# A change to a kernel

A Trainium2 kernel in raw Bass. Each change is traced through the code before it is run; then its result is given, and at the end why.

## The inputs

From the reference program:

~~~python
kernel_name = 'mk_xattn_ffn_d1_seqx_r8_09ea27'
~~~

The reference program's inputs, by name, type and shape:

~~~text
x: float32 [16, 64, 256]
ctx_2048: float32 [16, 64, 256]
L0_xattn_w: float32 [256]
L0_xattn_u: float32 [256]
L0_ffn_gate_w: float32 [256, 32]
L0_ffn_w_gate: float32 [32, 256, 96]
L0_ffn_w_up: float32 [32, 256, 96]
L0_ffn_w_down: float32 [32, 96, 256]
~~~

## The kernel

This version passes the check below. Parts that the changes do not touch are left out, as marked.

~~~python
from contextlib import ExitStack
import concourse.bass as bass
from concourse import mybir
F32 = mybir.dt.float32
F32R = mybir.dt.float32r
BF16 = mybir.dt.bfloat16
ALU = mybir.AluOpType
ACT = mybir.ActivationFunctionType
AX = mybir.AxisListType
P = 128
TOP = 8
EPS = 1e-5
LIMIT = 60.0
class Chain:
    def __init__(self, engine, sem):
        self.engine, self.sem, self.count, self.turn = engine, sem, 0, None
    def add(self, instruction):
        self.count += 1
        instruction.then_inc(self.sem, 1)
        return self.count if self.turn is None else self.turn * self.per_turn + self.count
    def wait(self, value):
        self.engine.wait_ge(self.sem, value)
    def link(self, instruction):
        self.wait(self.add(instruction))
    def enter(self, turn, per_turn):
        self.turn, self.per_turn, self.entered = turn, per_turn, self.count
    def leave(self, turns):
        assert self.count - self.entered == self.per_turn, (self.count - self.entered, self.per_turn)
        self.count += (turns - 1) * self.per_turn
        self.turn = None
class Unit:
    def __init__(self, n, tile, tiles, slot, norms, capped):
        self.n, self.tile, self.tiles, self.slot = n, tile, tiles, slot
        self.first_norm, self.second_norm = norms or (None, None)
        self.capped = capped
def program(nc, x, ctx_in, decay, bonus, gate_w, w_gate, w_up, w_down, out):
    NB, S, C = x.shape
    E, _, INTER = w_gate.shape
    T = NB * S
    TILES = T // P
    HALF = T // 2
    HT = TILES // 2
    KT = C // P
    BPT = P // S
    NT = 2
    CAP = 2 * (T * TOP // E)
    FT = E * INTER // P
    EG = 4
    GT = EG * INTER // P
    GF = EG * INTER
    QI = P // EG
    GROUPS = E // EG
    assert GT * P == GF and GT * QI == INTER and CAP >= HALF and KT == 2 and GROUPS % 2 == 0
    PART = KT * GF
    assert PART == GT * C
# ... lines 56 to 61 left out
    with ExitStack() as stack:
        def sb(name, shape, dt=F32):
            return stack.enter_context(nc.sbuf_tensor(name, shape, dt))
        def sem(name):
            return stack.enter_context(nc.semaphore(name))
# ... lines 67 to 80 left out
        gain = sb("gain", [P, KT])
        factors = [sb(f"factors{i}", [P, n * BPT * KT, S]) for i, n in enumerate((NT, 1))]
        gate_sb = sb("gate_sb", [P, KT, E])
        gate_hi = sb("gate_hi", [P, KT, E], F32R)
        gate_lo = sb("gate_lo", [P, KT, E], F32R)
        x_sb = sb("x_sb", [P, TILES, C])
        ctx_sb = sb("ctx_sb", [P, HT, C])
        ctx_tile = sb("ctx_tile", [P, 1, C])
        x1 = sb("x1", [P, TILES, C])
        h_hi = sb("h_hi", [P, KT, T], F32R)
        h_lo = sb("h_lo", [P, KT, T], F32R)
        route = sb("route", [3 * E, T], BF16)
        counts = sb("counts", [P, E])
        def sets(name, shape, dt=F32):
            return [sb(f"{name}{i}", shape(n), dt) for i, n in enumerate((NT, NT, 1))]
        PAIRS = BPT * KT
        stats, mv = sets("stats", lambda n: [P, n, 6]), sets("mv", lambda n: [P, n, 2])
        var, rstd = sets("var", lambda n: [P, n]), sets("rstd", lambda n: [P, n])
        neg_mean, offset = sets("neg_mean", lambda n: [P, n]), sets("offset", lambda n: [P, n])
        normed = sets("normed", lambda n: [P, n, C])
        keys = sets("keys", lambda n: [P, n * PAIRS, S])
        state = sets("state", lambda n: [P, 2, n * PAIRS, S])
        inv = sets("inv", lambda n: [P, n * PAIRS, S])
        mixed = sets("mixed", lambda n: [P, KT * n * P])
        def route_sets(name, shape, dt=F32):
            return [sb(f"{name}{i}", shape(n), dt) for i, n in enumerate((HT, 1))]
        replaced = route_sets("replaced", lambda n: [P, n, E])
        first_rest = sb("first_rest", [P, HT, E])
        rank = sb("rank", [P, 1, E])
        top, neg_max = route_sets("top", lambda n: [P, n, TOP]), route_sets("neg_max", lambda n: [P, n])
        top_sum = route_sets("top_sum", lambda n: [P, 2, n])
        mask = route_sets("mask", lambda n: [P, n, E], BF16)
        parts = route_sets("parts", lambda n: [P, n, 3 * E], BF16)
        tile_hi = sb("tile_hi", [P, KT, P], F32R)
        tile_lo = sb("tile_lo", [P, KT, P], F32R)
        raw = [sb(f"raw{i}", [P, 3, PART]) for i in range(2)]
# ... lines 117 to 124 left out
        bank = [stack.enter_context(nc.psum_tensor(f"bank{i}", [P, 512], F32)) for i in range(8)]
        y_ps, w_ps = bank[0:2], bank[4]
        ring = (bank[2], bank[3], bank[6])
        def g_ps(k):
            return ring[2 * k % 3]
        def u_ps(k):
            return ring[(2 * k + 1) % 3]
        k_ps = [bank[0], bank[2], bank[5]]
        mixed_ps = k_ps
# ... lines 134 to 138 left out
        def pairs(ps, n):
            return ps[:, 0:n * PAIRS * S].rearrange("p (b s) -> p b s", s=S)
        den_ps = [pairs(ps, n) for ps, n in zip(k_ps, (NT, NT, 1))]
        num_ps = [pairs(ps, n) for ps, n in zip(v_ps, (NT, NT, 1))]
        wts = [ps.rearrange("p (n e) -> p n e", e=E) for ps in logits_ps]
        rest = [first_rest, bank[7][:, 448:448 + E].rearrange("p (n e) -> p n e", e=E)]
# ... lines 145 to 156 left out
        k_normed, k_turned, v_turned = sem("k_normed"), sem("k_turned"), sem("v_turned")
        weights_ready, keys_ready, den_ready, inv_ready = sem("weights_ready"), sem("keys_ready"), sem("den_ready"), sem("inv_ready")
        mixed_ready, mixed_turned = sem("mixed_ready"), sem("mixed_turned")
        h_normed, h_turned, h_hi_ready, h_lo_ready = sem("h_normed"), sem("h_turned"), sem("h_hi_ready"), sem("h_lo_ready")
        logits_ready, max_ready, expd_ready = sem("logits_ready"), sem("max_ready"), sem("expd_ready")
        mask_ready, ranks_ready, parts_ready, parts_turned, route_ready = sem("mask_ready"), sem("ranks_ready"), sem("parts_ready"), sem("parts_turned"), sem("route_ready")
# ... lines 163 to 169 left out
        LATER = HT
        def later(n):
            return Unit(n, n + 2, 1, 2, (n * 2, n * 2 + 1), True)
# ... lines 173 to 175 left out
        def later_routed(n):
            return Unit(n - 1, n + 2, 1, 1, None, True)
        ROUTED = 1 + LATER
        TURNS = GROUPS // 2
        STEPS = GROUPS * GT
        TURN_STEPS = 2 * GT
        def raw_parts(slot, part):
            r = raw[slot][:, part, :]
            if part < 2:
                return r.rearrange("p (k m j) -> p k j m", k=KT, j=GT)
            return r
        def split_view(w, slot, part):
            v = w[slot][:, part, :]
            if part < 2:
                return v.rearrange("p (k j m) -> p k j m", k=KT, j=GT)
            return v
        def up_weight(w, slot, part, k, j):
            at = k * GF + j * P
            return w[slot][:, part, at:at + P]
        def down_weight(w, slot, j, m):
            return w[slot][:, 2, j * C:(j + 1) * C].rearrange("p (c k) -> p k c", k=KT)[:, m, :]
        block = stack.enter_context(nc.Block())
        @block.sync
        def _(sp):
            sp.dma_start(x_sb[:, 0:1, :], xt[:, 0:1, :]).then_inc(x_landed[0], 16)
            sp.dma_start(x_sb[:, NT:2 * NT, :], xt[:, NT:2 * NT, :]).then_inc(x_landed[1], 16)
            sp.dma_start(ctx_sb[:, NT:2 * NT, :], ct[:, NT:2 * NT, :]).then_inc(ctx_landed[1], 16)
            sp.dma_start(x_sb[:, HT:, :], xt[:, HT:, :]).then_inc(x_landed[2], 16)
            def load(slot, group):
                experts = bass.ds(group * EG, EG)
                for part, w in ((0, wg_dram), (1, wu_dram)):
                    sp.dma_start(raw[slot][:, part, :].rearrange("p (k e i) -> p k e i", k=KT, e=EG),
                                 w[:, :, experts, :]).then_inc(raw_landed[slot], 16)
                sp.dma_start(raw[slot][:, 2:3, :], wd_dram[:, bass.ds(group, 1), :]).then_inc(raw_landed[slot], 16)
            sp.dma_start(ctx_tile[:], ct[:, HT:HT + 1, :]).then_inc(tile_landed, 16)
            load(0, 0)
            load(1, 1)
            def load_context(n):
                sp.wait_ge(v_turned, n)
                sp.dma_start(ctx_tile[:], ct[:, bass.ds(n + 2, 1), :]).then_inc(tile_landed, 16)
            def reload(half, slot, it, group):
                done = it * 6 + (half * GROUPS + slot + 1) * 3
                sp.wait_ge(w_hi_ready, done)
                sp.wait_ge(w_lo_ready, done)
                load(slot, group)
            for half in range(2):
# ... lines 222 to 229 left out
            for quarter in range(4):
                sp.wait_ge(out_ready, quarter + 1)
                tiles = slice(quarter * NT, (quarter + 1) * NT)
                sp.dma_start(ot[:, tiles, :], x1[:, tiles, :]).then_inc(out_stored, 16)
            sp.wait_ge(out_stored, 64)
        @block.gpsimd
        def _(pool):
# ... lines 237 to 254 left out
            def split_low(slot, part, group):
                pool.wait_ge(w_hi_ready, group * 3 + part + 1)
                if not isinstance(group, int) or group >= 2:
                    pool.wait_ge(down_done, (group - 1) * GT + 2)
                pool.tensor_tensor(split_view(wlo, slot, part), raw_parts(slot, part),
                                   split_view(whi, slot, part).bitcast(F32), ALU.subtract).then_inc(w_lo_ready, 1)
            pool.wait_ge(consts_ready, 2)
            def power(u, norm):
                pool.wait_ge(var_ready, norm + 1)
                if u.slot == 2 and u is not early:
                    if norm is u.first_norm:
                        pool.wait_ge(h_normed, u.n)
                    else:
                        pool.wait_ge(k_normed, u.n + 1)
                chain.link(pool.tensor_tensor(rstd[u.slot][:], var[u.slot][:], neg_half[:, 0:u.tiles], ALU.pow))
                pool.tensor_tensor(offset[u.slot][:], neg_mean[u.slot][:], rstd[u.slot][:], ALU.mult).then_inc(rstd_ready, 1)
            def keep_low(u):
                pool.wait_ge(h_lo_ready, u.n + 1)
                pool.tensor_copy(h_lo[:, :, bass.ds(u.tile * P, P)], tile_lo[:].bitcast(F32)).then_inc(h_lo_kept, 1)
            for u in (*first_units, early):
                power(u, u.first_norm)
# ... lines 276 to 280 left out
            def product_low(n, k):
                pool.wait_ge(t_hi_ready, n + 2)
                pool.wait_ge(down_done, n + 1)
                pool.tensor_tensor(t_lo[k % 2][:], t_sb[:], t_hi[k % 2][:].bitcast(F32), ALU.subtract).then_inc(t_lo_ready, 1)
            def turn(half, it, front, back, final=False):
                for k in range(TURN_STEPS):
                    if not final or k < TURN_STEPS - 1:
                        product_low(it * TURN_STEPS + (half * STEPS + k), k)
                    if front and k == 0:
                        power(front, front.first_norm)
                    if front and k == 5:
                        power(front, front.second_norm)
                    ahead = k // GT + 1
                    if ahead == 1 or not final:
                        split_low(ahead % 2, k % GT, it * 2 + (half * GROUPS + ahead))
                    if back and k == 0:
                        keep_low(back)
            with pool.Fori(0, TURNS - 1) as it:
                chain.enter(it, 2)
# ... lines 300 to 306 left out
        def _(act):
            act.dma_start(x_sb[:, 1:NT, :], xt[:, 1:NT, :]).then_inc(x_landed[0], 16)
            act.dma_start(decay_sb[:], decay.rearrange("(p k) -> p k", k=KT)).then_inc(small_landed, 16)
            act.dma_start(bonus_sb[:], bonus.rearrange("(p k) -> p k", k=KT)).then_inc(small_landed, 16)
# ... lines 311 to 315 left out
            def decay_factors():
                act.wait_ge(small_landed, 32)
                act.wait_ge(zeroed, 1)
                for n, table in zip((NT, 1), factors):
                    for k in range(KT):
                        rows = table[:, k * n * BPT:(k + 1) * n * BPT, 1:]
                        nc.scalar.activation(rows, rows, ACT.Exp, bias=decay_sb[:, k:k + 1]).then_inc(factors_ready, 1)
                act.wait_ge(shift_ready, 1)
                nc.scalar.activation(gain[:], near[:], ACT.Exp).then_inc(factors_ready, 1)
            def exps(u):
                act.wait_ge(k_turned if u.slot < 2 else v_turned, u.n + 1)
                per = u.tiles * BPT
                for to in (keys[u.slot], den_ps[u.slot]):
                    for k in range(KT):
                        rows = slice(k * per, (k + 1) * per)
                        last = nc.scalar.activation(to[:, rows, :], den_ps[u.slot][:, rows, :], ACT.Exp, bias=shift[:, k:k + 1])
                    if to is keys[u.slot]:
                        last.then_inc(weights_ready, 1)
                last.then_inc(keys_ready, 1)
            def norm_apply(u, src, ready, norm):
                act.wait_ge(rstd_ready, norm + 1)
                for t in range(u.tiles):
                    tile = u.tile + t
                    last = nc.scalar.activation(normed[u.slot][:, t, :], src[:, bass.ds(tile, 1), :] if u.slot == 2 else src[:, tile, :],
                                                ACT.Identity, bias=offset[u.slot][:, t:t + 1], scale=rstd[u.slot][:, t:t + 1])
                last.then_inc(ready, 1)
            def norm_x(u):
                act.wait_ge(x_landed[u.slot], 32 if u.slot == 0 else 16)
                norm_apply(u, x_sb, k_normed, u.first_norm)
            def norm_h(u):
                norm_apply(u, x1, h_normed, u.second_norm)
            def invert():
                for u in first_units:
                    act.wait_ge(den_ready, u.n + 1)
                    chain.link(nc.scalar.activation(inv[u.slot][:], den_ps[u.slot], ACT.Ln))
                    nc.scalar.activation(inv[u.slot][:], inv[u.slot][:], ACT.Exp, scale=-1.0).then_inc(inv_ready, 1)
            def spread_experts():
                act.wait_ge(consts_ready, 2)
                nc.scalar.activation(spread[:], expert3[:, :, None].to_broadcast([3 * E, E, QI]), ACT.Copy).then_inc(tables_ready, 1)
            def take_h(u):
                act.wait_ge(h_turned, u.n + 1)
                cols = u.tiles * P
                fr = h_ps[u.slot][:, 0:KT * cols].rearrange("p (k t) -> p k t", k=KT)
                if u.slot < 2:
                    at = u.tile * P
                    nc.scalar.activation(h_hi[:, :, at:at + cols], fr, ACT.Copy).then_inc(h_hi_ready, 1)
                else:
                    nc.scalar.activation(tile_hi[:], fr, ACT.Copy).then_inc(h_hi_ready, 1)
                    act.wait_ge(h_hi_ready, u.n + 1)
                    nc.scalar.activation(h_hi[:, :, bass.ds(u.tile * P, P)], tile_hi[:].bitcast(F32), ACT.Copy)
            def route_exps(u):
                act.wait_ge(max_ready, u.n + 1)
                for t in range(u.tiles):
                    at = wts[u.slot][:, t, :]
                    last = nc.scalar.activation(at, at, ACT.Exp, bias=neg_max[u.slot][:, t:t + 1])
                last.then_inc(expd_ready, 1)
            def take_route(u):
                act.wait_ge(parts_turned, u.n + 1)
                cols = u.tiles * P
                fr = parts_ps[u.slot][0:3 * E, 0:cols]
                nc.scalar.activation(route[:, bass.ds(u.tile * P, cols)], fr, ACT.Copy).then_inc(route_ready, 1)
            def fetch_silu(n):
                act.wait_ge(silu_fetched, n + 1)
                nc.scalar.activation(table_out[:], table_in[:], ACT.Silu).then_inc(silu_fetched, 1)
            def split_high(slot, part, group):
                act.wait_ge(raw_landed[slot], group * 24 + (48 - slot * 24))
                if not isinstance(group, int) or group >= 2:
                    act.wait_ge(down_done, (group - 1) * GT + 2)
                nc.scalar.activation(split_view(whi, slot, part), raw_parts(slot, part), ACT.Copy).then_inc(w_hi_ready, 1)
# ... lines 385 to 388 left out
            for u in first_units:
                exps(u)
            norm_x(early)
            act.wait_ge(gate_landed, 16)
            nc.scalar.activation(gate_hi[:], gate_sb[:], ACT.Copy).then_inc(gate_hi_ready, 1)
            for part in range(3):
                split_high(0, part, 0)
            exps(early)
            invert()
            spread_experts()
            for u in first_units:
                norm_h(u)
            for u in first_units:
                take_h(u)
            route_exps(first_routed)
            def step(n, k, between=None):
                act.wait_ge(g_ready, n + 1)
                act.wait_ge(t1_ready, n + 1)
                nc.scalar.activation(s_sb[:], g_ps(k)[:], ACT.Silu).then_inc(s_ready, 1)
                if between:
                    between()
                act.wait_ge(t_ready, n + 2)
                act.wait_ge(down_done, n + 1)
                nc.scalar.activation(t_hi[k % 2][:], t_sb[:], ACT.Copy).then_inc(t_hi_ready, 1)
            def turn(half, it, front, back, routed, first_turn=False, final=False):
                def all_exps():
                    if back:
                        route_exps(routed)
                    if front:
                        exps(front)
                    fetch_silu(it * 2)
                beside = {2: all_exps}
                if first_turn:
                    beside[0] = lambda: (take_route(first_routed), norm_h(early))
                    beside[1] = lambda: take_h(back)
                if half == 0 and not first_turn:
                    fetch_silu(it * 2 - 1)
                for k in range(TURN_STEPS):
                    step(it * TURN_STEPS + (half * STEPS + k), k, beside.get(k) if half == 0 else None)
                    if back and k == 0 and not first_turn:
                        take_h(back)
                    ahead = k // GT + 1
                    if ahead == 1 or not final:
                        split_high(ahead % 2, k % GT, it * 2 + (half * GROUPS + ahead))
                    if front and k == (1 if first_turn else 0):
                        norm_x(front)
                    if front and k == TURN_STEPS - 1:
                        norm_h(front)
                    if back and k == TURN_STEPS - 1:
                        take_route(routed)
            def take_y(half):
                act.wait_ge(down_done, (half + 1) * STEPS + 2)
                if half:
                    act.wait_ge(y_turned, 2)
                for q in range(2):
                    cols = slice(q * NT * P, (q + 1) * NT * P)
                    nc.scalar.activation(y_sb[:, 0, cols], y_ps[0][:, cols], ACT.Copy).then_inc(y_copied[0], 1)
            turn(0, 0, later(3), later(2), later_routed(2), first_turn=True)
            with act.Fori(1, TURNS - 1) as it:
                turn(0, it, later(it + 3), later(it + 2), later_routed(it + 2))
# ... lines 449 to 455 left out
        def _(pe):
            def turn_kv(u):
                if u is first_units[0]:
                    pe.wait_ge(consts_ready, 1)
                pe.wait_ge(k_normed, u.n + 1)
                if u.slot < 2:
                    context = ctx_sb[:, u.tile:u.tile + u.tiles, :]
                else:
                    pe.wait_ge(tile_landed, (u.n - 1) * 16)
                    if u is not early:
                        pe.wait_ge(h_normed, u.n)
                    context = ctx_tile[:]
                for to, src, turned in ((k_ps[u.slot], normed[u.slot][:], k_turned), (v_ps[u.slot], context, v_turned)):
                    if turned is v_turned and u.slot < 2:
                        pe.wait_ge(ctx_landed[u.slot], 16)
                    for t in range(u.tiles):
                        rows = src[:, t, :].rearrange("p (c k) -> p k c", k=KT)
                        for k in range(KT):
                            at = (k * u.tiles + t) * P
                            last = nc.tensor.transpose(to[:, at:at + P], rows[:, k, :], ident[:])
                    last.then_inc(turned, 1)
            def turn_mixed(u):
                pe.wait_ge(mixed_ready, u.n + 1)
                for t in range(u.tiles):
                    for k in range(KT):
                        at = (t * KT + k) * P
                        last = nc.tensor.transpose(mixed_ps[u.slot][:, at:at + P],
                                                   mixed[u.slot][:, (k * u.tiles + t) * P:(k * u.tiles + t + 1) * P], ident[:])
                last.then_inc(mixed_turned, 1)
            def turn_h(u):
                pe.wait_ge(h_normed, u.n + 1)
                if u.slot == 2:
                    pe.wait_ge(route_ready, u.n - 1)
                for t in range(u.tiles):
                    rows = normed[u.slot][:, t, :].rearrange("p (c k) -> p k c", k=KT)
                    for k in range(KT):
                        at = (k * u.tiles + t) * P
                        last = nc.tensor.transpose(h_ps[u.slot][:, at:at + P], rows[:, k, :], ident[:])
                last.then_inc(h_turned, 1)
            def logits(u):
                if u is first_routed:
                    pe.wait_ge(gate_ready, 1)
                for t in range(u.tiles):
                    if t % NT == 0:
                        pe.wait_ge(h_hi_ready, u.n + (t // NT + 1 if u is first_routed else 2))
                        pe.wait_ge(h_lo_ready, u.n + (t // NT + 1 if u is first_routed else 2))
                    if u is first_routed:
                        cols = slice((u.tile + t) * P, (u.tile + t + 1) * P)
                        hi, lo = h_hi[:, :, cols], h_lo[:, :, cols]
                    else:
                        hi, lo = tile_hi[:], tile_lo[:]
                    terms = [(a, b, k) for k in range(KT) for a, b in ((hi, gate_hi), (hi, gate_lo), (lo, gate_hi))]
                    for n, (a, b, k) in enumerate(terms):
                        last = nc.tensor.matmul(logits_ps[u.slot][:, t * E:(t + 1) * E], a[:, k, :], b[:, k, :],
                                                start=(n == 0), stop=(n == len(terms) - 1))
                last.then_inc(logits_ready, 1)
            def ranks(u):
                pe.wait_ge(mask_ready, u.n + 1)
                if u is first_routed:
                    pe.wait_ge(consts_ready, 2)
                to = ranks_ps[u.slot]
                if u.capped:
                    for t in range(u.tiles):
                        for s in range(t + 1):
                            nc.tensor.matmul(to[:, t * E:(t + 1) * E], (earlier if s == t else ones_bf)[:], mask[u.slot][:, s, :],
                                             start=(s == 0), stop=(s == t))
                for s in range(u.tiles):
                    last = nc.tensor.matmul(to[:, u.tiles * E:(u.tiles + 1) * E], ones_bf[:], mask[u.slot][:, s, :],
                                            start=(s == 0), stop=(s == u.tiles - 1))
                last.then_inc(ranks_ready, 1)
            def turn_parts(u):
                pe.wait_ge(parts_ready, u.n + 1)
                to = parts_ps[u.slot]
                for t in range(u.tiles):
                    last = nc.tensor.transpose(to[0:3 * E, t * P:(t + 1) * P], parts[u.slot][:, t, :], ident_bf[:])
                last.then_inc(parts_turned, 1)
            def project(n, half, part, slot, j, group):
                tokens = slice(half * HALF, (half + 1) * HALF)
                ps, ready = ((g_ps(j), g_ready), (u_ps(j), u_ready))[part]
                if part == 0 and (not isinstance(n, int) or n >= 2):
                    pe.wait_ge(t_ready, n)
                elif part == 1 and (not isinstance(n, int) or n >= 1):
                    pe.wait_ge(s_ready, n)
                if j == 0:
# ... lines 540 to 542 left out
                for i, (w, h, k) in enumerate(terms):
                    last = nc.tensor.matmul(ps[:], up_weight(w, slot, part, k, j), h[:, k, tokens],
                                            start=(i == 0), stop=(i == len(terms) - 1))
                last.then_inc(ready, 1)
            def weights(n, half, group):
                pe.wait_ge(t1_ready, n + 1)
                nc.tensor.matmul(w_ps[:], spread[:].rearrange("p e i -> p (e i)")[:, bass.ds(group * P, P)],
                                 route[:, half * HALF:(half + 1) * HALF], start=True, stop=True).then_inc(w_turned, 1)
            def down(n, slot, j, odd, group, last_step=False):
# ... lines 552 to 563 left out
            def keep_clock(count):
                for i in range(count):
                    nc.tensor.matmul(bank[7][:], zeros_bf[:, 0:P], zeros_bf[:], start=(i == 0), stop=(i == count - 1))
            def start_sums():
                for m in range(KT):
                    nc.tensor.matmul(y_ps[m][:], zeros_bf[:, 0:P], zeros_bf[:], start=True, stop=False)
            def turn_output(half):
                if half:
                    pe.wait_ge(out_ready, 2)
                for q in range(2):
                    for k in range(KT):
                        pe.wait_ge(y_copied[k], half * 2 + q + 1)
                    for t in range(NT):
                        for k in range(KT):
                            at, token = (t * KT + k) * P, (q * NT + t) * P
                            last = nc.tensor.transpose(out_ps[q][:, at:at + P], y_sb[:, k, token:token + P], ident[:])
                    last.then_inc(y_turned, 1)
            def turn(half, it, front, back, routed, first_turn=False, last_turn=False):
                for k in range(TURN_STEPS):
                    n = it * TURN_STEPS + (half * STEPS + k)
                    slot, j = k // GT, k % GT
                    if half or not first_turn or k:
                        project(n, half, 1, slot, j, it * 2 + (half * GROUPS + slot))
                    if back and first_turn and k == 1:
                        project(n + 1, half, 0, 0, 2, 0)
                        turn_h(back)
                    if first_turn and k == 0:
                        pe.wait_ge(route_ready, ROUTED if half else 1)
                        if half == 0:
                            pe.wait_ge(tables_ready, 1)
                    if j == 0:
                        weights(n, half, it * 2 + slot)
                    if front and k == 1:
                        turn_kv(front)
                    if back and k == 1:
                        logits(routed)
                    if back and k == 3:
                        ranks(routed)
                    if front and k == 5:
                        turn_mixed(front)
                    if back and k == 5:
                        turn_parts(routed)
                    if half == 0 and first_turn and k == 0:
                        keep_clock(5)
                    elif half == 0 and first_turn and k == 1:
                        pass
                    elif k < TURN_STEPS - 1 or not last_turn:
                        project(n + 1, half, 0, (k + 1) // GT % 2, (k + 1) % GT,
                                it * 2 + (half * GROUPS + (k + 1) // GT))
                    elif half == 0:
                        pe.wait_ge(h_lo_kept, LATER)
                        project(n + 1, 1, 0, 0, 0, GROUPS)
                    if k > 0:
                        down(n - 1, (k - 1) // GT, (k - 1) % GT, (k - 1) % 2, it * 2 + (half * GROUPS + (k - 1) // GT))
                    elif not first_turn:
                        down(n - 1, 1, GT - 1, 1, None)
                    else:
                        if half:
                            turn_output(0)
                        start_sums()
                    if back and k == 0 and not first_turn:
                        turn_h(back)
            pe.sem_inc(down_done, 2)
            pe.wait_ge(consts_ready, 1)
            keep_clock(10)
            for u in (*first_units, early):
                turn_kv(u)
            pe.wait_ge(inv_ready, 1)
            keep_clock(7)
            turn_mixed(first_units[0])
            turn_mixed(first_units[1])
            keep_clock(18)
            turn_h(first_units[0])
            turn_h(first_units[1])
            keep_clock(5)
            logits(first_routed)
            project(0, 0, 0, 0, 0, 0)
            project(0, 0, 1, 0, 0, 0)
            project(1, 0, 0, 0, 1, 0)
            ranks(first_routed)
            turn_parts(first_routed)
            turn_mixed(early)
            turn(0, 0, later(3), later(2), later_routed(2), first_turn=True)
            with pe.Fori(1, TURNS - 1) as it:
                turn(0, it, later(it + 3), later(it + 2), later_routed(it + 2))
            turn(0, TURNS - 1, None, later(TURNS + 1), later_routed(TURNS + 1), last_turn=True)
            down(STEPS - 1, 1, GT - 1, 1, None, last_step=True)
            turn(1, 0, None, None, None, first_turn=True)
            with pe.Fori(1, TURNS - 1) as it:
                turn(1, it, None, None, None)
# ... lines 654 to 657 left out
        def _(dve):
# ... lines 659 to 667 left out
            def settle():
                dve.sem_inc(settled, 1)
            def link_settled(instruction):
                chain.link(instruction)
                settle()
            def norm_stats(src, *units):
                for u in units:
                    for t in range(u.tiles):
                        last = nc.vector.bn_stats(stats[u.slot][:, t, :], src[:, u.tile + t, :])
                link_settled(last)
                for u in units:
# ... lines 679 to 681 left out
                for u in units:
                    if src is x_sb and u.slot == 2 and u is not early:
                        dve.wait_ge(rstd_ready, u.first_norm)
                    nc.vector.tensor_scalar(neg_mean[u.slot][:], mv[u.slot][:, :, 0], -1.0, None, ALU.mult)
                    nc.vector.tensor_scalar(var[u.slot][:], mv[u.slot][:, :, 1], EPS, None, ALU.add).then_inc(var_ready, 1)
            def stats_x(u):
                dve.wait_ge(x_landed[u.slot], 32 if u.slot == 0 else 16)
                norm_stats(x_sb, u)
            def bonus_parts():
                dve.wait_ge(small_landed, 32)
                nc.vector.tensor_scalar(near[:], bonus_sb[:], LIMIT, -LIMIT, ALU.min, ALU.max)
                link(nc.vector.tensor_scalar(shrink[:], bonus_sb[:], -1.0, 0.0, ALU.mult, ALU.min))
                nc.vector.tensor_scalar(shift[:], shrink[:], -LIMIT, None, ALU.max).then_inc(shift_ready, 1)
            def flat(a):
                return a.rearrange("p b s -> p (b s)")
            def by_row(a):
                return a[:].rearrange("p (b s) -> p b s", s=S)
            def recur(u):
                s, per = u.slot, u.tiles * BPT
                by_decay = factors[0 if s < 2 else 1][:]
                q, p = den_ps[s], num_ps[s]
                dve.wait_ge(v_turned, u.n + 1)
                link(nc.vector.tensor_scalar(by_row(mixed[s])[:, :, 0:1], p[:, :, 0:1], -1.0 if s < 2 else 1.0, None, ALU.mult))
                dve.wait_ge(weights_ready, u.n + 1)
                weighed = chain.add(nc.vector.tensor_tensor(p, keys[s][:], p, ALU.mult))
                dve.wait_ge(keys_ready, u.n + 1)
                dve.wait_ge(factors_ready, 2 * KT + 1)
                q_done = chain.add(nc.vector.tensor_tensor_scan(flat(state[s][:, 1]), flat(by_decay), flat(q), 0.0, ALU.mult, ALU.add))
                chain.wait(weighed)
                p_done = chain.add(nc.vector.tensor_tensor_scan(flat(state[s][:, 0]), flat(by_decay), flat(p), 0.0, ALU.mult, ALU.add))
                for now, before, done in ((q, state[s][:, 1], q_done), (p, state[s][:, 0], p_done)):
                    chain.wait(done)
                    for k in range(KT):
                        rows = slice(k * per, (k + 1) * per)
                        last = nc.vector.scalar_tensor_tensor(out=now[:, rows, 1:], in0=now[:, rows, 1:], scalar=gain[:, k:k + 1],
                                                              in1=before[:, rows, 0:S - 1], op0=ALU.mult, op1=ALU.add)
                    if done is q_done and s < 2:
                        last.then_inc(den_ready, 1)
                    else:
                        latest = chain.add(last)
                return latest
            def invert(u, done):
                chain.wait(done)
                link(nc.vector.reciprocal(inv[u.slot][:], den_ps[u.slot]))
            def recur_and_invert(u):
                invert(u, recur(u))
            def mix(u):
                s = u.slot
                inverse = inv[s][:]
                if s < 2:
                    dve.wait_ge(inv_ready, u.n + 1)
                    link(nc.vector.tensor_tensor(den_ps[s], den_ps[s], inverse, ALU.mult))
                    link(nc.vector.scalar_tensor_tensor(out=inverse, in0=den_ps[s], scalar=2.0, in1=inverse,
                                                        op0=ALU.subtract, op1=ALU.mult))
                nc.vector.tensor_tensor(by_row(mixed[s])[:, :, 1:], num_ps[s][:, :, 1:], inverse[:, :, 1:],
                                        ALU.mult).then_inc(mixed_ready, 1)
            def add_mixed(*units):
                for u in units:
                    dve.wait_ge(mixed_turned, u.n + 1)
                    for t in range(u.tiles):
                        y = mixed_ps[u.slot][:, t * C:(t + 1) * C].rearrange("p (k c) -> p c k", k=KT)
                        last = nc.vector.tensor_tensor(x1[:, u.tile + t, :].rearrange("p (c k) -> p c k", k=KT),
                                                       x_sb[:, u.tile + t, :].rearrange("p (c k) -> p c k", k=KT), y,
                                                       ALU.subtract if u.slot < 2 else ALU.add)
                link_settled(last)
                norm_stats(x1, *units)
            def h_low(u):
                dve.wait_ge(h_hi_ready, u.n + 1)
                cols = slice(u.tile * P, (u.tile + u.tiles) * P) if u.slot < 2 else None
                fr = h_ps[u.slot][:, 0:KT * u.tiles * P].rearrange("p (k t) -> p k t", k=KT)
                hi, lo = (h_hi[:, :, cols], h_lo[:, :, cols]) if u.slot < 2 else (tile_hi[:], tile_lo[:])
                nc.vector.tensor_tensor(lo, fr, hi.bitcast(F32), ALU.subtract).then_inc(h_lo_ready, 1)
            def largest(u):
                dve.wait_ge(logits_ready, u.n + 1)
                n = slice(0, u.tiles)
                nc.vector.tensor_reduce(neg_max[u.slot][:, n], wts[u.slot], AX.X, ALU.max, negate=True).then_inc(max_ready, 1)
            def choose(u):
                dve.wait_ge(expd_ready, u.n + 1)
                settle()
# ... lines 761 to 776 left out
            def weigh(u):
                s, n = u.slot, slice(0, u.tiles)
                def count():
                    dve.wait_ge(ranks_ready, u.n + 1)
                    link(nc.vector.tensor_tensor(counts[:], counts[:], ranks_ps[s][:, u.tiles * E:(u.tiles + 1) * E], ALU.add))
# ... lines 782 to 790 left out
                first = chain.add(nc.vector.tensor_copy(part[0], wts[s][:, n, :]))
                if not u.capped:
                    count()
                chain.wait(first)
# ... lines 795 to 797 left out
            for u in first_units:
                stats_x(u)
            bonus_parts()
            stats_x(early)
            recur(first_units[0])
            recur(first_units[1])
            for u in first_units:
                mix(u)
            add_mixed(*first_units)
            in_hand = recur(early)
            dve.wait_ge(gate_hi_ready, 1)
            nc.vector.tensor_tensor(gate_lo[:], gate_sb[:], gate_hi[:].bitcast(F32), ALU.subtract).then_inc(gate_ready, 1)
            invert(early, in_hand)
            for u in first_units:
                h_low(u)
            mix(early)
            largest(first_routed)
            choose(first_routed)
            weigh(first_routed)
            def step(n, k, group):
                dve.wait_ge(w_turned, group + 1)
                dve.wait_ge(s_ready, n + 1)
                dve.wait_ge(t_ready, n + 1)
                nc.vector.tensor_tensor(t1_sb[:], w_ps[:], s_sb[:], ALU.mult).then_inc(t1_ready, 1)
                dve.wait_ge(t1_ready, n + 2)
                dve.wait_ge(u_ready, n + 1)
                dve.wait_ge(t_hi_ready, n + 1)
                dve.wait_ge(t_lo_ready, n + 1)
                nc.vector.tensor_tensor(t_sb[:], u_ps(k)[:], t1_sb[:], ALU.mult).then_inc(t_ready, 1)
            def turn(half, it, front, back, routed, first_turn=False):
                beside = {0: [(stats_x, front), (h_low, back)],
                          1: [(largest, routed)], 2: [(choose, routed)], 3: [(recur_and_invert, front)],
                          4: [(mix, front), (weigh, routed)], 5: [(add_mixed, front)]}
                if first_turn:
                    beside[0] = [(add_mixed, early)] + beside[0]
                for k in range(TURN_STEPS):
                    step(it * TURN_STEPS + (half * STEPS + k), k, it * 2 + (half * GROUPS + k // GT))
                    for stage, u in beside.get(k, []):
                        if u:
                            stage(u)
            LINKS = 21
            def take_y(half):
                dve.wait_ge(down_done, (half + 1) * STEPS + 2)
                if half:
                    dve.wait_ge(y_turned, 2)
                for q in range(2):
                    cols = slice(q * NT * P, (q + 1) * NT * P)
                    nc.vector.tensor_copy(y_sb[:, 1, cols], y_ps[1][:, cols]).then_inc(y_copied[1], 1)
            def add_output(half):
                for q in range(2):
                    dve.wait_ge(y_turned, half * 2 + q + 1)
                    for t in range(NT):
                        y = out_ps[q][:, t * C:(t + 1) * C].rearrange("p (k c) -> p c k", k=KT)
                        rows = x1[:, half * HT + q * NT + t, :].rearrange("p (c k) -> p c k", k=KT)
                        last = nc.vector.tensor_tensor(rows, rows, y, ALU.add)
                    last.then_inc(out_ready, 1)
            turn(0, 0, later(3), later(2), later_routed(2), first_turn=True)
            with dve.Fori(0, TURNS - 2) as again:
                chain.enter(again, LINKS)
# ... lines 857 to 870 left out
_INS = ['x', 'ctx_2048', 'L0_xattn_w', 'L0_xattn_u', 'L0_ffn_gate_w', 'L0_ffn_w_gate', 'L0_ffn_w_up', 'L0_ffn_w_down']
_OUTS = [((16, 64, 256), 'float32')]
def kernel(**inputs):
# ... lines 874 to 879 left out
    for name in _INS:
        a = _np.ascontiguousarray(inputs[name])
        arrays[f"in_{name}_dram"] = a
        args.append(nc.dram_tensor(f"in_{name}_dram", a.shape, _mybir.dt.from_np(a.dtype), kind="ExternalInput").ap())
    for i, (shape, dtype) in enumerate(_OUTS):
        dt = _mybir.dt.from_np(_np.dtype(dtype))
        args.append(nc.dram_tensor(f"out_{i}_dram", shape, dt, kind="ExternalOutput").ap())
# ... lines 887 to 891 left out
~~~

## The check

Each version is built for the chip and then run in the instruction-level simulator with its race detector on. The run must end, and the outputs must be finite and agree with the reference within bounds. A version can fail by a data race, a semaphore race, a deadlock, NaN or inf, wrong values, a read of memory that it has not written, or a refusal by the build. The simulator fills memory that was never written with NaN and refuses most reads of bytes that still belong to an earlier tile. The race detector takes semaphore waits and drains, with what follows from them, as order. Queue order serves between TensorE's matmuls and transposes, except in the row-tile case below; on another engine it does not order a compute instruction's write after an earlier compute instruction's read, whatever the distance. It also counts as data races, when nothing orders them, two engines on one PSUM bank and 32-partition quadrant, reads included; two matmuls from different row tiles of one tiling mode into one bank and quadrant; and two Pool instructions in which different Q7 cores both read or both write the same 16 partitions, the cores being counted from each operand's start partition. A wait on an engine's compute instruction covers its earlier compute instructions. Most reads of SBUF or PSUM bytes last written under another tensor's name are refused, padding included.

## Change 1, to the kernel above

~~~diff
--- before.py
+++ after.py
@@ -412,21 +412,18 @@
                 nc.scalar.activation(t_hi[k % 2][:], t_sb[:], ACT.Copy).then_inc(t_hi_ready, 1)
             def turn(half, it, front, back, routed, first_turn=False, final=False):
                 def all_exps():
+                    if front:
+                        exps(front)
                     if back:
                         route_exps(routed)
-                    if front:
-                        exps(front)
                     fetch_silu(it * 2)
-                beside = {2: all_exps}
+                beside = {1: lambda: take_h(back), 2: all_exps}
                 if first_turn:
                     beside[0] = lambda: (take_route(first_routed), norm_h(early))
-                    beside[1] = lambda: take_h(back)
                 if half == 0 and not first_turn:
                     fetch_silu(it * 2 - 1)
                 for k in range(TURN_STEPS):
                     step(it * TURN_STEPS + (half * STEPS + k), k, beside.get(k) if half == 0 else None)
-                    if back and k == 0 and not first_turn:
-                        take_h(back)
                     ahead = k // GT + 1
                     if ahead == 1 or not final:
                         split_high(ahead % 2, k % GT, it * 2 + (half * GROUPS + ahead))
@@ -595,14 +592,10 @@
                         weights(n, half, it * 2 + slot)
                     if front and k == 1:
                         turn_kv(front)
-                    if back and k == 1:
-                        logits(routed)
                     if back and k == 3:
                         ranks(routed)
                     if front and k == 5:
                         turn_mixed(front)
-                    if back and k == 5:
-                        turn_parts(routed)
                     if half == 0 and first_turn and k == 0:
                         keep_clock(5)
                     elif half == 0 and first_turn and k == 1:
@@ -623,6 +616,10 @@
                         start_sums()
                     if back and k == 0 and not first_turn:
                         turn_h(back)
+                    if back and k == 1:
+                        logits(routed)
+                    if back and k == 5:
+                        turn_parts(routed)
             pe.sem_inc(down_done, 2)
             pe.wait_ge(consts_ready, 1)
             keep_clock(10)
@@ -696,8 +693,8 @@
                 return a.rearrange("p b s -> p (b s)")
             def by_row(a):
                 return a[:].rearrange("p (b s) -> p b s", s=S)
-            def recur(u):
-                s, per = u.slot, u.tiles * BPT
+            def sums(u):
+                s = u.slot
                 by_decay = factors[0 if s < 2 else 1][:]
                 q, p = den_ps[s], num_ps[s]
                 dve.wait_ge(v_turned, u.n + 1)
@@ -709,7 +706,10 @@
                 q_done = chain.add(nc.vector.tensor_tensor_scan(flat(state[s][:, 1]), flat(by_decay), flat(q), 0.0, ALU.mult, ALU.add))
                 chain.wait(weighed)
                 p_done = chain.add(nc.vector.tensor_tensor_scan(flat(state[s][:, 0]), flat(by_decay), flat(p), 0.0, ALU.mult, ALU.add))
-                for now, before, done in ((q, state[s][:, 1], q_done), (p, state[s][:, 0], p_done)):
+                return q_done, p_done
+            def fractions(u, q_done, p_done):
+                s, per = u.slot, u.tiles * BPT
+                for now, before, done in ((den_ps[s], state[s][:, 1], q_done), (num_ps[s], state[s][:, 0], p_done)):
                     chain.wait(done)
                     for k in range(KT):
                         rows = slice(k * per, (k + 1) * per)
@@ -723,8 +723,13 @@
             def invert(u, done):
                 chain.wait(done)
                 link(nc.vector.reciprocal(inv[u.slot][:], den_ps[u.slot]))
-            def recur_and_invert(u):
-                invert(u, recur(u))
+            def recur(u):
+                return fractions(u, *sums(u))
+            in_sums = {}
+            def begin_sums(u):
+                in_sums[u.slot] = sums(u)
+            def end_sums(u):
+                invert(u, fractions(u, *in_sums[u.slot]))
             def mix(u):
                 s = u.slot
                 inverse = inv[s][:]
@@ -825,8 +830,8 @@
                 dve.wait_ge(t_lo_ready, n + 1)
                 nc.vector.tensor_tensor(t_sb[:], u_ps(k)[:], t1_sb[:], ALU.mult).then_inc(t_ready, 1)
             def turn(half, it, front, back, routed, first_turn=False):
-                beside = {0: [(stats_x, front), (h_low, back)],
-                          1: [(largest, routed)], 2: [(choose, routed)], 3: [(recur_and_invert, front)],
+                beside = {0: [(stats_x, front)], 1: [(h_low, back), (largest, routed)],
+                          2: [(choose, routed), (begin_sums, front)], 3: [(end_sums, front)],
                           4: [(mix, front), (weigh, routed)], 5: [(add_mixed, front)]}
                 if first_turn:
                     beside[0] = [(add_mixed, early)] + beside[0]
~~~

### Trace

**Step 1. The hunks.**
- ACT `all_exps`: `exps(front)` now precedes `route_exps(routed)`. Touches `keys[2]`, `den_ps[2]` (bank 5), `wts`, `weights_ready`, `keys_ready`, `expd_ready`.
- ACT `beside[1] = take_h(back)` in every half-0 turn. The call after step 0 of later turns is removed. Touches `h_turned`, `h_ps[2]`, `tile_hi`, `h_hi`, `h_hi_ready`.
- PE: `logits(routed)` and `turn_parts(routed)` move to the ends of k=1 and k=5, behind `project` and `down`.
- DVE: `recur` is split into `sums` and `fractions`. `begin_sums` and `end_sums` replace `recur_and_invert`; `in_sums` carries the chain values.
- DVE: `h_low(back)` moves from k=0 to k=1. `begin_sums` goes to k=2 after `choose`, and `end_sums` to k=3.

**Step 2. Sizes.** S=64, C=256, T=1024 give TILES=8, HT=4, BPT=2, KT=2, PAIRS=4. The back of the last turn, `later(TURNS + 1)`, must be unit 5, so TURNS=4. The three parts selected by `k % GT` give GT=3 and TURN_STEPS=6. Front/back are 3/2, 4/3, 5/4, none/5 in turns 0 to 3. No buffer grows.

**Step 3. Does the DVE chain still count right?** `sums` adds one link, then `weighed`, `q_done` and `p_done`. `fractions` adds `latest` (for slot 2 also the one on q), and `invert` adds one. The same adds are made as in `recur`, so LINKS=21 holds. `q_done` from `begin_sums` is used by `end_sums` in the same traced turn, so its register expression is still valid. The increments come from one engine in order. This closes.

**Step 4. Can `begin_sums` meet ACT on bank 5?** Before it, `choose` runs `dve.wait_ge(expd_ready, u.n + 1)`. ACT now issues `exps(front)` before `route_exps`, so that wait covers the exps writes to `den_ps[2]`. On PE, `turn_kv(front)` is covered by `v_turned`, and `turn_mixed` comes only at k=5 behind `mixed_ready`. In the last turn there is no front. The reordering on ACT is what closes this.

**Step 5. Can the moved waits deadlock?** In turn 1, n=6. PE k=0 ends with `turn_h(back)`, which needs `h_normed` and `route_ready` from turn 0. ACT step 7 increments `s_ready` and then takes h. DVE step 7 needs `s_ready` 8, `u_ready` 8, `t_hi_ready` 8 and `t_lo_ready` 8.
- Pool issues `product_low(6)`, which gives `t_lo_ready` 8, before `keep_low(back)` at k=0, so Pool blocking there does not starve DVE step 7.
- PE k=1 runs its projections before `logits`; the gate projection for step 8 needs `t_ready` 8, given by DVE step 6. Parts of `down` are left out, but its printed inputs for step 6 are already produced.
- DVE `h_low` then gives `h_lo_ready`, which releases Pool and PE.

In turn 0, PE does `turn_h(back)` inside k=1 before `down`, and ACT already took h in step 1. At k=5, `weigh` precedes DVE step 5, so `parts_ready` comes in time for `turn_parts`. No cycle is found.

**Step 6. Do the PSUM readers of h stay safe?** `h_low` still follows `h_hi_ready`, and `logits` still follows `h_lo_ready`. The mapping of `h_ps`, `v_ps` and `logits_ps` is left out. Could `turn_kv(front)` share a bank with `h_ps[2]`? Before the change DVE `h_low` came after `stats_x(front)` and nothing ordered `turn_kv` behind it, so a passing version needs them on different banks. The later `take_h` meets no new bank user in `turn_kv`.

**Step 7. What else did the removed `take_h` wait guard?** It ran `act.wait_ge(h_turned, u.n + 1)` before `norm_x(front)`. Two accesses share `normed[2]`:
- PE `turn_h(back)` reads `rows = normed[u.slot][:, t, :]`.
- ACT `norm_x(front)` writes `normed[u.slot][:, t, :]`.

Both units have slot 2. In turn 0, `norm_x(front)` comes at k=1 after step 1, whose `between` holds `take_h`; `h_turned` 3 therefore protects the write. That turn closes.

**Step 8. Turn 1, it=1, n=6: front is unit 4, back is unit 3.** ACT order is now step 6, `split_high(1, 0, 3)`, `norm_x(unit 4)`, then step 7 with `take_h(unit 3)`, whose wait is `h_turned` 4. The write precedes that wait. Is another path ordering it behind PE's `turn_h(unit 3)`?
- Step 6 waits `g_ready` 7 and `t1_ready` 7, then `t_ready` 8 and `down_done` 7. With `pe.sem_inc(down_done, 2)` as the start, 7 means `down(4)`.
- `split_high` for group 3 waits `down_done` (3-1)*3+2 = 8, meaning `down(5)`. PE issues `down(n - 1)`, which is `down(5)`, before `turn_h(back)` in k=0. That wait covers what came before it, not the following transposes.
- `norm_x` waits `x_landed[2]` 16, a load from the start, and `rstd_ready`.
- `rstd_ready` comes from Pool `power(unit 4, first_norm)`, which waits `var_ready` and `h_normed` 4. The latter is ACT's own `norm_h(unit 3)` in turn 0, a producer of the data and not its reader.
- `var_ready` comes from DVE `stats_x` after step 6. That step needs `w_turned`, `s_ready` and `u_ready` 7, all from PE work ahead of `turn_h`. Part of `norm_stats` is left out; its printed lines hold no wait on `h_turned`.
- `turn_kv(front)` waits `k_normed`, which follows the write and orders nothing before it.

**Step 9. Does PE order help?** TensorE completes matmuls in program order, but ACT observes only semaphores, and none it waits on is raised by or after `turn_h(unit 3)`. The Trainium skill's architecture overview says each engine has its own instruction stream and synchronizes only through semaphores. The write to `normed[2]` by ACT and the read by the PE transposes are unordered. The same holds in turn 2 (front 5, back 4). Turn 3 has no front.

**Step 10. Other shared buffers.** `tile_hi` is rewritten later than before, with `logits` of the prior unit long complete through `logits_ready` and `expd_ready`. `mixed[2]` column 0 is written at k=2, after the earlier `mixed_turned` wait in `add_mixed`. Neither gives a fault.

**Step 11. Weighing.** The DVE and PE moves trace through without a cycle. The move of `take_h` past `norm_x(front)` loses the only wait that held the overwrite of `normed[2]` behind `turn_h(back)` in turns 1 and 2. The race detector works from order, so it should report this whatever the timing. Wrong values could follow only if the write really overtook the read. The forecast is a data race on `normed[2]`, first met in turn 1.

Verdict before the run: it fails with a data race (chance of passing: 5 in 100).

### Result

The version failed with a data race.

~~~text
RaceCondition: Single-core race (core 0)
WRITE(normed2) without proper synchronization with prior op READ(normed2) which is PE instruction #264, but this WRITE is only synchronized with PE instructions through #263.
Prior Instruction I-1411 :  PE Matmult wait:S[route_ready]>=R[PE_tmp_1408] out=[dt.float32@bank7_set:[[512, 128], [1, 128]]] in=[dt.float32@ident_set:[[128, 128], [1, 128]], dt.float32@normed2_set:[[256, 128], [2, 128]]] start_tensor_calc=True stop_tensor_calc=True is_transpose=True tile_size=(128, 128) tile_position=(0, 0) 
Current Instruction I-719 : ACT Activation out=[dt.float32@normed2_set:[[256, 128], [1, 256]]] in=[dt.float32@x_sb_set:R[Activation_tmp_717][[2048, 128], [1, 256]], dt.float32@offset2_set:[[1, 128], [1, 1]], dt.float32@rstd2_set:[[1, 128], [1, 1]], 0] func=ActivationFunctionType.Identity  update:S[k_normed]++1
~~~

## Trying a fix

Steps 7 and 8 found this. The message's READ, PE #264 into bank7, is the transpose in `turn_h(back)`; its WRITE is `norm_x(front)` to `normed[2]`, ordered only through #263. The write must follow a `h_turned` wait, which `take_h` at k=1 already supplies.

~~~diff
--- before.py
+++ after.py
@@ -428,5 +428,5 @@
                     if ahead == 1 or not final:
                         split_high(ahead % 2, k % GT, it * 2 + (half * GROUPS + ahead))
-                    if front and k == (1 if first_turn else 0):
+                    if front and k == 1:
                         norm_x(front)
                     if front and k == TURN_STEPS - 1:
~~~

Every front turn now writes `normed[2]` after `take_h(back)` has waited for `h_turned`, as turn 0 already does. The new risk is a deadlock: `turn_kv(front)` holds PE at k=1 until the later `k_normed`. In turn 1, ACT step 7 needs only `down(5)`, the gate projection from k=0 and the up projection issued before `turn_kv`, so no cycle appears. Unprinted bank mappings leave some doubt about a second fault. Chance of passing: 82 in 100.

The patched version passed the check.

The pass confirms the missing order and its cure; the patched version was not run on a chip. The "needs only" list for ACT step 7 is too short: `take_h` in that step also needs `turn_h(back)`, still ahead of `turn_kv`, and the step waits for DVE's `t1_ready` and `t_ready`. In later turns the patch moves `norm_x(front)` from before step 1 to after it; `act.wait_ge(h_turned, front.n)` before it at k=0 should order the write without that move, which was not run.

## Why change 1 failed

Before the change, `take_h(back)` ran after step 0 in later turns, so its `act.wait_ge(h_turned, u.n + 1)` stood ahead of `norm_x(front)`. The deciding rule is in the Trainium skill's architecture overview: engines synchronize only through semaphores, and unsynced access to one memory is a real hazard. A chip could transpose unit 4's normalized x in place of unit 3's normalized x1, giving wrong values; not run.

The trace in hindsight. Step 8 decided it: the one printed wait that comes close reaches `down(5)`, just short of the transposes.

One detail of the trace is wrong and one is loose. Step 8 counts `s_ready` among PE work, while ACT's Silu raises it, after waiting on PE's `g_ready`. Step 10 reaches a true conclusion but leaves out a link: ACT itself raises `expd_ready`, and it learns that the prior `logits` are complete through `max_ready`, which DVE raises after `logits_ready`.

Step 4 credits the ACT reordering for bank 5. For `den_ps` the `keys_ready` wait inside `sums` already suffices; whether `num_ps` shares that bank rests on the mapping of `v_ps`, which is left out. Step 6 inferred separate banks from the earlier pass; the message shows the `turn_h` output in bank7, while `k_ps[2]` is `bank[5]`. The patched version's pass shows no checker fault left in the DVE and PE moves of steps 3 to 5.

To carry over. When a consumer call carrying a semaphore wait moves later on an engine, list the accesses it no longer precedes and find, for each shared slot, which remaining wait, direct or through another engine, covers the other engine's last conflicting access. A wait on the instruction just before that access does not cover it.
